# A first raw-Bass GNN kernel: two residual layers with gathers, one-hot aggregation matmuls, and per-engine loops under hand-written semaphores

A Trainium2 kernel in raw Bass, reviewed for correctness before it was run.

## The reference

~~~python
import numpy as np
import jax
import jax.numpy as jnp
def _softmax(x, axis=-1):
    return jax.nn.softmax(x, axis=axis)
def _gelu(x):
    return jax.nn.gelu(x, approximate=True)
def _silu(x):
    return jax.nn.silu(x)
def _sigmoid(x):
    return jax.nn.sigmoid(x)
def _layernorm(x, axis=-1, eps=1e-05):
    m = jnp.mean(x, axis=axis, keepdims=True)
    v = jnp.var(x, axis=axis, keepdims=True)
    return (x - m) / jnp.sqrt(v + eps)
def _scatter_add(tgt, idx, src, axis=0):
    return tgt.at[idx].add(src)
def _segment_sum(src, seg, n):
    return jax.ops.segment_sum(src, seg, n)
kernel_name = 'mk_gnn_preln_d2_gnn_r8_1de512'
def setup_inputs(seed: int=0):
    np.random.seed(seed)
    _w = jnp.asarray
    def _rec_inputs():
        import jax
        import jax.numpy as jnp
        _gk = jax.random.key(seed)
        x = -0.0005121 + 1.001 * jax.random.normal(jax.random.fold_in(_gk, 1), (6250, 64), jnp.float32)
        src = jax.random.randint(jax.random.fold_in(_gk, 2), (200000,), 0, 6250, jnp.int32)
        dst = jax.random.randint(jax.random.fold_in(_gk, 3), (200000,), 0, 6250, jnp.int32)
        _o = jnp.argsort(dst, stable=True)
        src = src[_o]
        dst = dst[_o]
        edge_type_32 = jax.random.randint(jax.random.fold_in(_gk, 13), (200000,), 0, 32, jnp.int32)
        edge_weight = jax.random.uniform(jax.random.fold_in(_gk, 14), (200000,), jnp.float32, 0.0, 0.999996)
        return (x, src, dst, edge_type_32, edge_weight)
    x, src, dst, edge_type_32, edge_weight = _rec_inputs()
    def _L0_gnn_setup():
        import jax, jax.numpy as jnp
        import numpy as np
        N = 6250
        E = 100000
        IN = 64
        OUT = 64
        R = 32
        B = 4
        key = jax.random.key(seed)
        ks = jax.random.split(key, 8)
        h = jax.random.normal(ks[0], (N, IN), dtype=jnp.float32)
        weight = jax.random.normal(ks[1], (B, IN, OUT), dtype=jnp.float32) * (1.0 / np.sqrt(IN))
        w_comp = jax.random.normal(ks[2], (R, B), dtype=jnp.float32) * (1.0 / np.sqrt(B))
        bias = jax.random.normal(ks[3], (OUT,), dtype=jnp.float32) * 0.02
        src = jax.random.randint(ks[4], (E,), 0, N)
        dst = jax.random.randint(ks[5], (E,), 0, N)
        etype = jax.random.randint(ks[6], (E,), 0, R)
        edge_norm = jax.random.uniform(ks[7], (E,), dtype=jnp.float32)
        return {'h': h, 'weight': weight, 'w_comp': w_comp, 'bias': bias, 'edge_norm': edge_norm, 'src': src, 'dst': dst, 'etype': etype}
    _L0_gnn_all = _L0_gnn_setup()
    _L0_gnn_in = {k: v for k, v in _L0_gnn_all.items() if k in ('weight', 'w_comp', 'bias')}
    del _L0_gnn_all
    def _L1_gnn_setup():
        import jax, jax.numpy as jnp
        import numpy as np
        N_NODES = 6250
        def _sage_conv(x, src, dst, W_l, b_l, W_r):
            msg = x[src]
            agg = jax.ops.segment_sum(msg, dst, num_segments=N_NODES)
            cnt = jax.ops.segment_sum(jnp.ones((src.shape[0],), x.dtype), dst, num_segments=N_NODES)
            mean = agg / jnp.maximum(cnt, 1.0)[:, None]
            return mean @ W_l + b_l + x @ W_r
        key = jax.random.key(seed)
        ks = jax.random.split(key, 8)
        d_in, hid, d_out = (64, 32, 64)
        E = 100000
        x = jax.random.normal(ks[0], (N_NODES, d_in), dtype=jnp.float32)
        edge_index = jax.random.randint(ks[1], (2, E), 0, N_NODES, dtype=jnp.int64)
        s1 = 1.0 / np.sqrt(d_in)
        s2 = 1.0 / np.sqrt(hid)
        W1_l = jax.random.normal(ks[2], (d_in, hid), dtype=jnp.float32) * s1
        W1_r = jax.random.normal(ks[3], (d_in, hid), dtype=jnp.float32) * s1
        b1 = jnp.zeros((hid,), jnp.float32)
        W2_l = jax.random.normal(ks[4], (hid, d_out), dtype=jnp.float32) * s2
        W2_r = jax.random.normal(ks[5], (hid, d_out), dtype=jnp.float32) * s2
        b2 = jnp.zeros((d_out,), jnp.float32)
        return {'x': x, 'edge_index': edge_index, 'W1_l': W1_l, 'b1': b1, 'W1_r': W1_r, 'W2_l': W2_l, 'b2': b2, 'W2_r': W2_r}
    _L1_gnn_all = _L1_gnn_setup()
    _L1_gnn_in = {k: v for k, v in _L1_gnn_all.items() if k in ('W1_l', 'b1', 'W1_r', 'W2_l', 'b2', 'W2_r')}
    del _L1_gnn_all
    return {'x': x, 'src': src, 'dst': dst, 'edge_type_32': edge_type_32, 'edge_weight': edge_weight, 'L0_gnn_weight': _L0_gnn_in['weight'], 'L0_gnn_w_comp': _L0_gnn_in['w_comp'], 'L0_gnn_bias': _L0_gnn_in['bias'], 'L1_gnn_W1_l': _L1_gnn_in['W1_l'], 'L1_gnn_b1': _L1_gnn_in['b1'], 'L1_gnn_W1_r': _L1_gnn_in['W1_r'], 'L1_gnn_W2_l': _L1_gnn_in['W2_l'], 'L1_gnn_b2': _L1_gnn_in['b2'], 'L1_gnn_W2_r': _L1_gnn_in['W2_r']}
def reference(x, src, dst, edge_type_32, edge_weight, L0_gnn_weight, L0_gnn_w_comp, L0_gnn_bias, L1_gnn_W1_l, L1_gnn_b1, L1_gnn_W1_r, L1_gnn_W2_l, L1_gnn_b2, L1_gnn_W2_r):
    import jax
    import jax.numpy as jnp
    def _L0_gnn_ref(h, weight, w_comp, bias, edge_norm, src, dst, etype):
        import jax, jax.numpy as jnp
        import numpy as np
        N = 6250
        E = 100000
        IN = 64
        OUT = 64
        R = 32
        B = 4
        coeff = w_comp[etype]
        h_src = h[src]
        msg_b = jnp.einsum('ei,bio->ebo', h_src, weight)
        msg = jnp.einsum('ebo,eb->eo', msg_b, coeff)
        msg = msg * edge_norm[:, None]
        agg = jax.ops.segment_sum(msg, dst, num_segments=N)
        return jax.nn.relu(agg + bias)
    def _L1_gnn_ref(x, edge_index, W1_l, b1, W1_r, W2_l, b2, W2_r):
        import jax, jax.numpy as jnp
        import numpy as np
        N_NODES = 6250
        def _sage_conv(x, src, dst, W_l, b_l, W_r):
            msg = x[src]
            agg = jax.ops.segment_sum(msg, dst, num_segments=N_NODES)
            cnt = jax.ops.segment_sum(jnp.ones((src.shape[0],), x.dtype), dst, num_segments=N_NODES)
            mean = agg / jnp.maximum(cnt, 1.0)[:, None]
            return mean @ W_l + b_l + x @ W_r
        src, dst = (edge_index[0], edge_index[1])
        h = jax.nn.relu(_sage_conv(x, src, dst, W1_l, b1, W1_r))
        return _sage_conv(h, src, dst, W2_l, b2, W2_r)
    edge_index = jnp.stack([src, dst])
    h = jnp.maximum(_layernorm(x, axis=-1), 0.0)
    x = x + _L0_gnn_ref(h, L0_gnn_weight, L0_gnn_w_comp, L0_gnn_bias, edge_weight, src, dst, edge_type_32)
    h = jnp.maximum(_layernorm(x, axis=-1), 0.0)
    x = x + _L1_gnn_ref(h, edge_index, L1_gnn_W1_l, L1_gnn_b1, L1_gnn_W1_r, L1_gnn_W2_l, L1_gnn_b2, L1_gnn_W2_r)
    return x
_drawn_inputs = setup_inputs
def setup_inputs(seed=0):
    import zlib
    import numpy as np
    out = dict(_drawn_inputs(seed))
    spreads = {'L1_gnn_b1': (0.0, 0.1), 'L1_gnn_b2': (0.0, 0.1)}
    factors = {'L0_gnn_bias': 7.095}
    for name, (base, spread) in spreads.items():
        noise = np.random.default_rng([zlib.crc32(name.encode()), seed]).standard_normal(out[name].shape)
        drawn = base * np.exp(spread * noise) if base else spread * noise
        out[name] = jnp.asarray(drawn.astype(out[name].dtype))
    for name, factor in factors.items():
        out[name] = (out[name] * factor).astype(out[name].dtype)
    return out
~~~

## The kernel

A first version; none has passed the check yet.

The kernel computes a relational basis-decomposition layer followed by a two-step SAGE layer, each behind a layer norm and ReLU. Edges are sorted by destination, so each group of 512 edges falls into a 32-node window. Source rows are gathered from a DRAM table, one-hot matmuls sum them into a PSUM window, and VectorE adds that window into a node-wide accumulator at a register-held base. The basis contraction and the SAGE projections then run per node on TensorE, and a column of ones carries the in-degree count.

~~~python
from contextlib import ExitStack
import concourse.bass as bass
from concourse import mybir
def gnn_kernel(nc, x, src, dst, etype, weight_e, w_basis, w_comp, bias,
               w1_l, b1, w1_r, w2_l, b2, w2_r, out):
    f32, bf16, i32, u32 = mybir.dt.float32, mybir.dt.bfloat16, mybir.dt.int32, mybir.dt.uint32
    ALU, ACT, AX = mybir.AluOpType, mybir.ActivationFunctionType, mybir.AxisListType.X
    P = 128
    N, D = x.shape
    E = src.shape[0]
    NB, NR = w_basis.shape[0], w_comp.shape[0]
    HID = w1_l.shape[1]
    EPS = 1e-5
    TPG = 4
    WIN = 32
    U = 8
    SUB = 128
    BLK = -(-E // (P * SUB))
    FULL_T = E // SUB
    REST = E - FULL_T * SUB
    GROUPS = -(-(-(-E // SUB)) // (TPG * U)) * U
    STEPS = GROUPS // U
    GB = P // TPG
    GALL = BLK * GB
    TALL = BLK * P
    NBLK = -(-N // P)
    NREST = N - (NBLK - 1) * P
    ACCW = NBLK * P + WIN
    XMAX = -(-N // WIN)
    XP = 125
    XN = N // XP
    CG = 14
    CHUNKS = GROUPS // CG
    TAILG = (FULL_T // TPG) % CG
    assert XP * XN == N and CHUNKS * CG == GROUPS and NR * TPG == P and D == 64
    tables = [nc.dram_tensor(f"table{k}", (N, D), f32).ap() for k in range(3)]
    meta_dram = nc.dram_tensor("meta_dram", (2, GALL), i32).ap()
    with ExitStack() as ctx:
        def sb(name, shape, dt):
            return ctx.enter_context(nc.sbuf_tensor(name, shape, dt))
        def sem(name):
            return ctx.enter_context(nc.semaphore(name))
        dst_rows = sb("dst_rows", [P, BLK, SUB], i32)
        src_rows = sb("src_rows", [P, BLK, SUB], i32)
        wgt_rows = sb("wgt_rows", [P, BLK, SUB], f32)
        edge_rows_f = sb("edge_rows_f", [P, 2, BLK, SUB], f32)
        dst_rows_f, src_rows_f = edge_rows_f[:, 0, :, :], edge_rows_f[:, 1, :, :]
        dst_rel = sb("dst_rel", [P, TALL], f32)
        src_cols = sb("src_cols", [P, TALL], f32)
        wgt_cols = sb("wgt_cols", [P, TALL], f32)
        coef = sb("coef", [P, GROUPS * TPG, NB], f32)
        low_high = sb("low_high", [P, 2, 16], f32)
        low_high_t = sb("low_high_t", [BLK, 2, GB], f32)
        meta_t = sb("meta_t", [BLK, 2, GB], i32)
        meta = sb("meta", [1, 2, GALL], i32)
        base_bc = sb("base_bc", [P, GALL], i32)
        shift = sb("shift", [P, XMAX], f32)
        shift_i = sb("shift_i", [P, XMAX], i32)
        types = sb("types", [P, 2, CG * SUB], i32)
        types_hot = sb("types_hot", [P, 2, CG * SUB], bf16)
        rel_i = sb("rel_i", [P, 1], i32)
        rel_of_p = sb("rel_of_p", [P, 1], f32)
        comp_f = sb("comp_f", [P, TPG * NB], f32)
        comp_r = sb("comp_r", [P, TPG * NB], f32)
        comp_parts = sb("comp_parts", [P, 3, TPG * NB], bf16)
        ident = sb("ident", [P, P], f32)
        iota_i = sb("iota_i", [P, WIN], i32)
        iota = sb("iota", [P, WIN], f32)
        idx = sb("idx", [P, U, TPG], i32)
        rows = sb("rows", [P, U, TPG, D], f32)
        hot = sb("hot", [P, 2, TPG, WIN], f32)
        wts = sb("wts", [P, 2, TPG, NB, WIN], f32)
        x_rel = sb("x_rel", [P, TPG], f32)
        x_hot = sb("x_hot", [P, TPG, WIN], f32)
        x_wts = sb("x_wts", [P, TPG, NB, WIN], f32)
        acc = sb("acc", [P, 2, ACCW], f32)
        node_rows_a = sb("node_rows_a", [P, XN, D], f32)
        xa = node_rows_a[0:XP, :, :]
        g_rows = node_rows_a[:, 0:NBLK, :]
        xc = sb("xc", [P, XN, D], f32)
        iota_pads = sb("iota_pads", [P, SUB], f32)
        xb = types[:, :, :].rearrange("p a n -> p (a n)").bitcast(f32)[:, 0:NBLK * D].rearrange(
            "p (b d) -> p b d", d=D)
        centred = edge_rows_f[:, :, :, :].rearrange("p a b e -> p (a b e)")[:, 0:NBLK * D].rearrange(
            "p (b d) -> p b d", d=D)
        stat = sb("stat", [P, 4, XN], f32)
        recip_cnt = sb("recip_cnt", [P, NBLK], f32)
        basis_sb = sb("basis_sb", [P, 2, D], f32)
        w1_sb = sb("w1_sb", [D, 2 * HID], f32)
        w2l_sb = sb("w2l_sb", [D, D], f32)
        w2r_sb = sb("w2r_sb", [HID, D], f32)
        bias_bc = sb("bias_bc", [P, D], f32)
        b1_bc = sb("b1_bc", [P, HID], f32)
        b2_bc = sb("b2_bc", [P, D], f32)
        ps = ctx.enter_context(nc.psum_tensor("ps", [P, 8, 512], f32))
        s_pad = sem("s_pad")
        s_dst = sem("s_dst")
        s_src = sem("s_src")
        s_wgt = sem("s_wgt")
        s_xa = sem("s_xa")
        s_comp = sem("s_comp")
        s_consts = sem("s_consts")
        s_types = [sem(f"s_types{n}") for n in range(2)]
        types_over = sem("types_over")
        s_xb = sem("s_xb")
        s_types_pad = sem("s_types_pad")
        pool_consts = sem("pool_consts")
        dve_step = sem("dve_step")
        rows_cast = sem("rows_cast")
        low_high_ready = sem("low_high_ready")
        low_high_tr = sem("low_high_tr")
        meta_ready = sem("meta_ready")
        meta_stored = sem("meta_stored")
        meta_back = sem("meta_back")
        tr_done = sem("tr_done")
        dst_copied = sem("dst_copied")
        cols_copied = sem("cols_copied")
        comp_ready = sem("comp_ready")
        hot_ready = sem("hot_ready")
        coef_mm = sem("coef_mm")
        coef_done = sem("coef_done")
        var_ready = sem("var_ready")
        std_ready = sem("std_ready")
        table_rows_ready = sem("table_rows_ready")
        table_stored = sem("table_stored")
        idx_ready = sem("idx_ready")
        slots_free = sem("slots_free")
        gathers_begun = sem("gathers_begun")
        gathered = [sem(f"gathered{u}") for u in range(U)]
        onehot_ready = sem("onehot_ready")
        wts_ready = sem("wts_ready")
        mm_done = sem("mm_done")
        psum_free = sem("psum_free")
        x_step = sem("x_step")
        x_wts_ready = sem("x_wts_ready")
        x_mm_done = sem("x_mm_done")
        sums_ready = sem("sums_ready")
        node_mm = sem("node_mm")
        node_in = sem("node_in")
        ps_read = sem("ps_read")
        s_out = sem("s_out")
        block = ctx.enter_context(nc.Block())
        def node_rows(dram, first, last):
            return dram[first * P:last * P, :].rearrange("(b p) d -> p b d", p=P)
        @block.sync
        def _(sp):
            sp.wait_ge(s_pad, 3)
            full = FULL_T // P
            for dram, tile, s in ((dst, dst_rows, s_dst), (src, src_rows, s_src), (weight_e, wgt_rows, s_wgt)):
                sp.dma_start(tile[:, 0:full, :],
                             dram[0:full * P * SUB].rearrange("(b p e) -> p b e", p=P, e=SUB)).then_inc(s, 16)
                left = FULL_T - full * P
                sp.dma_start(tile[0:left, full, :],
                             dram[full * P * SUB:FULL_T * SUB].rearrange("(p e) -> p e", e=SUB)).then_inc(s, 16)
                sp.dma_start(tile[left:left + 1, full, 0:REST],
                             dram[FULL_T * SUB:E].rearrange("(p e) -> p e", p=1)).then_inc(s, 16)
            sp.wait_ge(meta_ready, 1)
            for k in range(2):
                sp.dma_start(meta_dram[k, :].rearrange("(b g) -> b g", g=GB), meta_t[:, k, :]).then_inc(meta_stored, 16)
            sp.wait_ge(meta_stored, 32)
            sp.dma_start(meta[0:1, :, :], meta_dram.rearrange("(p k) g -> p k g", p=1)).then_inc(meta_back, 16)
            sp.dma_start(base_bc[:, :], meta_dram[0:1, :].to_broadcast([P, GALL])).then_inc(meta_back, 16)
            for c in range(CHUNKS):
                if c >= 2:
                    sp.wait_ge(hot_ready, c - 1)
                for t in range(TPG):
                    dst_t = types[t * NR:(t + 1) * NR, c % 2, :].rearrange("p (g e) -> p g e", e=SUB)
                    if c < CHUNKS - 1:
                        lo = c * CG * TPG * SUB
                        rows_t = etype[lo:lo + CG * TPG * SUB].rearrange("(a g t e) -> a t g e", a=1, t=TPG, e=SUB)
                        sp.dma_start(dst_t, rows_t[:, t, :, :].to_broadcast([NR, CG, SUB])).then_inc(s_types[c % 2], 16)
                        continue
                    if t == 0:
                        sp.wait_ge(s_types_pad, 1)
                    lo = c * CG * TPG * SUB
                    rows_t = etype[lo:lo + TAILG * TPG * SUB].rearrange("(a g t e) -> a t g e", a=1, t=TPG, e=SUB)
                    sp.dma_start(dst_t[:, 0:TAILG, :],
                                 rows_t[:, t, :, :].to_broadcast([NR, TAILG, SUB])).then_inc(s_types[c % 2], 16)
                    lo += (TAILG * TPG + t) * SUB
                    n = min(SUB, E - lo)
                    if n > 0:
                        sp.dma_start(dst_t[:, TAILG, 0:n],
                                     etype[lo:lo + n].rearrange("(a e) -> a e", a=1).to_broadcast([NR, n])
                                     ).then_inc(s_types[c % 2], 16)
            sp.wait_ge(types_over, 1)
            sp.dma_start(xb[:, 0:NBLK - 1, :], node_rows(x, 0, NBLK - 1)).then_inc(s_xb, 16)
            sp.dma_start(xb[0:NREST, NBLK - 1, :], x[(NBLK - 1) * P:N, :]).then_inc(s_xb, 16)
        tail_dmas = TPG + sum(E > ((CHUNKS - 1) * CG * TPG + TAILG * TPG + t) * SUB for t in range(TPG))
        @block.gpsimd
        def _(pool):
            pool.iota(iota_i[:, :], [[1, WIN]], base=0, channel_multiplier=0).then_inc(pool_consts, 1)
            pool.iota(rel_i[:, :], [[0, 1]], base=0, channel_multiplier=1).then_inc(pool_consts, 1)
            pool.iota(shift_i[:, :], [[-WIN, XMAX]], base=-WIN, channel_multiplier=0).then_inc(pool_consts, 1)
            pool.memset(ident[:, :], 0.0).then_inc(pool_consts, 1)
            pool.wait_ge(pool_consts, 4)
            pool.affine_select(out=ident[:, :], in_=ident[:, :], compare_op=ALU.not_equal, fill=1.0, base=0,
                               pattern=[[-1, P]], channel_multiplier=1).then_inc(pool_consts, 1)
            for k in range(3):
                pool.wait_ge(table_stored, (16, 48, 80)[k])
                with pool.Fori(0, STEPS) as it:
                    for u in range(U):
                        pool.wait_ge(idx_ready, it * U + (GROUPS * k + u + 1))
                        pool.wait_ge(slots_free, it * U + (GROUPS * k + u + 1))
                        pool.sem_inc(gathers_begun, 1)
                        for t in range(TPG):
                            pool.indirect_dma_start(
                                rows[:, u, t, :], None, tables[k],
                                bass.IndirectOffsetOnAxis(ap=idx[:, u, t:t + 1].bitcast(u32), axis=0),
                            ).then_inc(gathered[u], 16)
        @block.scalar
        def _(act):
            act.dma_start(xa[:, :, :], x.rearrange("(p j) d -> p j d", p=XP)).then_inc(s_xa, 16)
            act.wait_ge(s_pad, 4)
            for t in range(TPG):
                act.dma_start(comp_f[t * NR:(t + 1) * NR, t * NB:(t + 1) * NB], w_comp).then_inc(s_comp, 16)
            for b in range(NB):
                act.dma_start(basis_sb[(b // 2) * D:(b // 2 + 1) * D, b % 2, :], w_basis[b, :, :]).then_inc(s_consts, 16)
            act.dma_start(w1_sb[:, 0:HID], w1_l).then_inc(s_consts, 16)
            act.dma_start(w1_sb[:, HID:2 * HID], w1_r).then_inc(s_consts, 16)
            act.dma_start(w2l_sb[0:HID, :], w2_l).then_inc(s_consts, 16)
            act.dma_start(w2r_sb[:, :], w2_r).then_inc(s_consts, 16)
            for vec, tile, n in ((bias, bias_bc, D), (b1, b1_bc, HID), (b2, b2_bc, D)):
                act.dma_start(tile[:, :], vec.rearrange("(a n) -> a n", a=1).to_broadcast([P, n])).then_inc(s_consts, 16)
            act.wait_ge(var_ready, 1)
            act.activation(stat[0:XP, 3, :], stat[0:XP, 2, :], ACT.Sqrt).then_inc(std_ready, 1)
            act.wait_ge(table_rows_ready, 1)
            act.dma_start(tables[0].rearrange("(p j) d -> p j d", p=XP), xc[0:XP, :, :]).then_inc(table_stored, 16)
            for n in range(4, 12):
                tile = src_cols if n < 8 else wgt_cols
                q, w = (n % 4) * 512, min(512, TALL - (n % 4) * 512)
                act.wait_ge(tr_done, n + 1)
                act.activation(tile[:, q:q + w], ps[:, n % 6, 0:w], ACT.Copy).then_inc(cols_copied, 1)
            act.wait_ge(cols_copied, 8)
            for k in range(3):
                if k:
                    act.wait_ge(table_rows_ready, k + 1)
                    act.dma_start(node_rows(tables[k], 0, NBLK - 1), g_rows[:, 0:NBLK - 1, :]).then_inc(table_stored, 16)
                    act.dma_start(tables[k][(NBLK - 1) * P:N, :], g_rows[0:NREST, NBLK - 1, :]).then_inc(table_stored, 16)
                with act.Fori(0, STEPS) as it:
                    for u in range(U):
                        act.wait_ge(gathered[u], it * (16 * TPG) + 16 * TPG * STEPS * k)
                        act.activation(idx[:, u, :], src_cols[:, bass.ds(it * (U * TPG) + u * TPG, TPG)],
                                       ACT.Copy).then_inc(idx_ready, 1)
                if k == 0:
                    act.wait_ge(var_ready, 2)
                    act.activation(stat[:, 3, 0:NBLK], stat[:, 2, 0:NBLK], ACT.Sqrt).then_inc(std_ready, 1)
            act.wait_ge(table_rows_ready, 4)
            act.dma_start(node_rows(out, 0, NBLK - 1), g_rows[:, 0:NBLK - 1, :]).then_inc(s_out, 16)
            act.dma_start(out[(NBLK - 1) * P:N, :], g_rows[0:NREST, NBLK - 1, :]).then_inc(s_out, 16)
            act.wait_ge(s_out, 32)
        @block.vector
        def _(dve):
            steps = [0]
            def link(ins):
                steps[0] += 1
                ins.then_inc(dve_step, 1)
                dve.wait_ge(dve_step, steps[0])
            dve.memset(dst_rows[:, BLK - 1, :], -1).then_inc(s_pad, 1)
            dve.memset(src_rows[:, BLK - 1, :], 0).then_inc(s_pad, 1)
            dve.memset(wgt_rows[:, BLK - 1, :], 0.0).then_inc(s_pad, 1)
            dve.memset(w2l_sb[:, :], 0.0)
            dve.memset(comp_f[:, :], 0.0).then_inc(s_pad, 1)
            dve.memset(hot[:, :, :, :], 0.0)
            def norm(rows_in, mid, res, p, n, waits):
                st = stat[0:p, :, 0:n]
                link(dve.tensor_reduce(st[:, 0, :], rows_in, axis=AX, op=ALU.add))
                link(dve.tensor_scalar(st[:, 0, :], st[:, 0, :], 1.0 / D, None, ALU.mult))
                mean = st[:, 0, :].unsqueeze(2).to_broadcast([p, n, D])
                link(dve.tensor_tensor(mid, rows_in, mean, ALU.subtract))
                link(dve.tensor_tensor(res, mid, mid, ALU.mult))
                link(dve.tensor_reduce(st[:, 1, :], res, axis=AX, op=ALU.add))
                dve.tensor_scalar(st[:, 2, :], st[:, 1, :], 1.0 / D, EPS, ALU.mult, ALU.add).then_inc(var_ready, 1)
                dve.wait_ge(std_ready, waits)
                link(dve.reciprocal(st[:, 1, :], st[:, 3, :]))
                scale = st[:, 1, :].unsqueeze(2).to_broadcast([p, n, D])
                return dve.scalar_tensor_tensor(out=res, in0=mid, scalar=0.0, in1=scale, op0=ALU.max, op1=ALU.mult)
            dve.wait_ge(s_xa, 16)
            mid = acc[0:XP, 0, 0:XN * D].rearrange("p (j d) -> p j d", d=D)
            link(norm(xa, mid, xc[0:XP, :, :], XP, XN, 1))
            dve.nop().then_inc(table_rows_ready, 1)
            dve.memset(acc[:, :, :], 0.0)
            dve.wait_ge(s_dst, 48)
            link(dve.tensor_copy(dst_rows_f[:, :, :], dst_rows[:, :, :]))
            dve.wait_ge(s_src, 48)
            link(dve.tensor_copy(src_rows_f[:, :, :], src_rows[:, :, :]))
            dve.engine_nop().then_inc(rows_cast, 1)
            link(dve.tensor_reduce(low_high[:, 1, 0:BLK], dst_rows_f[:, :, :], axis=AX, op=ALU.max))
            last = dst_rows_f[:, BLK - 1, :]
            pads = iota_pads[:, :]
            link(dve.tensor_scalar(pads, last, 0.0, 1.0e6, ALU.is_lt, ALU.mult))
            link(dve.tensor_tensor(pads, pads, last, ALU.add))
            dve.tensor_reduce(low_high[:, 0, 0:BLK - 1], dst_rows_f[:, 0:BLK - 1, :], axis=AX, op=ALU.min)
            link(dve.tensor_reduce(low_high[:, 0, BLK - 1:BLK], pads, axis=AX, op=ALU.min))
            dve.engine_nop().then_inc(low_high_ready, 1)
            dve.wait_ge(low_high_tr, 1)
            tr = ps[0:BLK, 6, 0:2 * P].rearrange("b (k g t) -> b k g t", k=2, t=TPG)
            dve.tensor_reduce(low_high_t[:, 0, :], tr[:, 0, :, :], axis=AX, op=ALU.min)
            link(dve.tensor_reduce(low_high_t[:, 1, :], tr[:, 1, :, :], axis=AX, op=ALU.max))
            link(dve.tensor_scalar(low_high_t[:, 0, :], low_high_t[:, 0, :], float(N - 1), None, ALU.min))
            link(dve.tensor_tensor(low_high_t[:, 1, :], low_high_t[:, 1, :], low_high_t[:, 0, :], ALU.subtract))
            link(dve.tensor_scalar(low_high_t[:, 1, :], low_high_t[:, 1, :], 0.0, None, ALU.max))
            link(dve.tensor_copy(meta_t[:, :, :], low_high_t[:, :, :]))
            dve.tensor_single_scalar(meta_t[:, 1, :], meta_t[:, 1, :], WIN.bit_length() - 1,
                                     ALU.logical_shift_right).then_inc(meta_ready, 1)
            dve.wait_ge(pool_consts, 5)
            dve.tensor_copy(iota[:, :], iota_i[:, :])
            dve.tensor_copy(shift[:, :], shift_i[:, :])
            link(dve.tensor_single_scalar(rel_i[:, :], rel_i[:, :], NR - 1, ALU.bitwise_and))
            link(dve.tensor_copy(rel_of_p[:, :], rel_i[:, :]))
            for n in range(4):
                q, w = n * 512, min(512, TALL - n * 512)
                dve.wait_ge(tr_done, n + 1)
                dve.tensor_copy(dst_rel[:, q:q + w], ps[:, n % 6, 0:w]).then_inc(dst_copied, 1)
            dve.wait_ge(dst_copied, 4)
            dve.wait_ge(meta_back, 32)
            by_group = dst_rel[:, :].rearrange("p (g t) -> p g t", t=TPG)
            link(dve.tensor_tensor(by_group, by_group,
                                   base_bc[:, :].unsqueeze(2).to_broadcast([P, GALL, TPG]), ALU.subtract))
            dve.wait_ge(s_comp, 16 * TPG)
            link(dve.tensor_copy(comp_parts[:, 0, :], comp_f[:, :]))
            link(dve.tensor_tensor(comp_r[:, :], comp_f[:, :], comp_parts[:, 0, :], ALU.subtract))
            link(dve.tensor_copy(comp_parts[:, 1, :], comp_r[:, :]))
            link(dve.tensor_tensor(comp_r[:, :], comp_r[:, :], comp_parts[:, 1, :], ALU.subtract))
            dve.tensor_copy(comp_parts[:, 2, :], comp_r[:, :]).then_inc(comp_ready, 1)
            dve.wait_ge(cols_copied, 8)
            for c in range(CHUNKS):
                n = c // 2
                more = 16 * (TPG * n if c < CHUNKS - 1 else TPG * n + tail_dmas - TPG)
                dve.wait_ge(s_types[c % 2], more + 16 * TPG)
                if c >= 2:
                    dve.wait_ge(coef_mm, c - 1)
                dve.tensor_scalar(types_hot[:, c % 2, :], types[:, c % 2, :], rel_of_p[:, 0:1], None,
                                  ALU.is_equal).then_inc(hot_ready, 1)
                if c == CHUNKS - 3:
                    dve.wait_ge(hot_ready, c + 1)
                    dve.memset(types[:, (CHUNKS - 1) % 2, :], -1).then_inc(s_types_pad, 1)
                for d in ([c - 1] if c else []) + ([c] if c == CHUNKS - 1 else []):
                    dve.wait_ge(coef_mm, d + 1)
                    tiles = slice(d * CG * TPG, (d + 1) * CG * TPG)
                    dve.tensor_tensor(coef[:, tiles, :],
                                      ps[:, 6 + d % 2, 0:CG * TPG * NB].rearrange("p (t b) -> p t b", b=NB),
                                      wgt_cols[:, tiles].unsqueeze(2).to_broadcast([P, CG * TPG, NB]),
                                      ALU.mult).then_inc(coef_done, 1)
            dve.wait_ge(coef_done, CHUNKS)
            dve.memset(xb[:, NBLK - 1, :], 0.0).then_inc(types_over, 1)
            dve.nop().then_inc(slots_free, U)
            iota_w = iota[:, :].unsqueeze(1).to_broadcast([P, TPG, WIN])
            def weigh(into, hots, cf):
                return dve.tensor_tensor(into, hots.unsqueeze(2).to_broadcast([P, TPG, NB, WIN]),
                                         cf.unsqueeze(3).to_broadcast([P, TPG, NB, WIN]), ALU.mult)
            x_done = dve.alloc_register("dve_x_done")
            x_steps = dve.alloc_register("dve_x_steps")
            x_base = dve.alloc_register("dve_x_base")
            prev = dve.alloc_register("dve_prev_base")
            dve.reg_mov(x_done, 0)
            dve.reg_mov(x_steps, 0)
            regs = [dve.alloc_register(f"dve_meta{n}") for n in range(2 * U)]
            def aggregate(k):
                parts, nb = (P, 2) if k == 0 else (D, 1)
                dve.reg_mov(prev, 0)
                dve.memset(ps[:, 1, 0:2 * WIN], 0.0).then_inc(psum_free, 1 if k == 0 else 0) if k == 0 else \
                    link(dve.memset(ps[:, 1, 0:2 * WIN], 0.0))
                def add_sums(slot, base, i_expr):
                    into = acc[0:parts, 0:nb, bass.ds(base, WIN)]
                    dve.wait_ge(mm_done, i_expr + GROUPS * k)
                    dve.wait_ge(psum_free, i_expr + (GROUPS + 1) * k + 1)
                    dve.tensor_tensor(into, into, ps[0:parts, slot, 0:nb * WIN].rearrange("p (b w) -> p b w", w=WIN),
                                      ALU.add).then_inc(psum_free, 1)
                with dve.Fori(0, STEPS) as it:
                    dve.load(regs[0:U], meta[0:1, 0, bass.ds(it * U, U)])
                    dve.load(regs[U:2 * U], meta[0:1, 1, bass.ds(it * U, U)])
                    for u in range(U):
                        i = it * U + u
                        tile0 = it * (U * TPG) + u * TPG
                        extra = dve.snap(regs[U + u], min_val=0, max_val=XMAX - 1)
                        rel = dst_rel[:, bass.ds(tile0, TPG)]
                        cf = coef[:, bass.ds(tile0, TPG), :]
                        dve.tensor_tensor(hot[:, u % 2, :, :], iota_w, rel.unsqueeze(2).to_broadcast([P, TPG, WIN]),
                                          ALU.is_equal).then_inc(onehot_ready if k == 0 else wts_ready, 1)
                        with dve.If(extra > 0):
                            dve.reg_mov(x_base, regs[u])
                            with dve.Fori(0, extra) as j:
                                dve.tensor_scalar(x_rel[:, :], rel, shift[:, bass.ds(j, 1)], None,
                                                  ALU.add).then_inc(x_step, 1)
                                dve.wait_ge(x_step, dve.snap(x_steps) + 1)
                                ins = dve.tensor_tensor(x_hot[:, :, :], iota_w,
                                                        x_rel[:, :].unsqueeze(2).to_broadcast([P, TPG, WIN]),
                                                        ALU.is_equal)
                                if k == 0:
                                    ins.then_inc(x_step, 1)
                                    dve.wait_ge(x_step, dve.snap(x_steps) + 2)
                                    weigh(x_wts[:, :, :, :], x_hot[:, :, :], cf).then_inc(x_wts_ready, 1)
                                else:
                                    ins.then_inc(x_wts_ready, 1)
                                dve.reg_add(x_base, x_base, WIN)
                                into = acc[0:parts, 0:nb,
                                           bass.ds(dve.snap(x_base, min_val=0, max_val=ACCW - WIN), WIN)]
                                dve.wait_ge(x_mm_done, dve.snap(x_done) + 1)
                                dve.wait_ge(psum_free, i + (GROUPS + 1) * k + 1)
                                dve.tensor_tensor(into, into,
                                                  ps[0:parts, 2, 0:nb * WIN].rearrange("p (b w) -> p b w", w=WIN),
                                                  ALU.add).then_inc(x_step, 1)
                                dve.reg_add(x_done, x_done, 1)
                                dve.reg_add(x_steps, x_steps, 3 if k == 0 else 2)
                                dve.wait_ge(x_step, dve.snap(x_steps))
                        if k == 0:
                            dve.wait_ge(onehot_ready, i + 1)
                            weigh(wts[:, u % 2, :, :, :], hot[:, u % 2, :, :], cf).then_inc(wts_ready, 1)
                        add_sums((u + 1) % 2, dve.snap(prev, min_val=0, max_val=N - 1), i)
                        dve.reg_mov(prev, regs[u])
                add_sums(1, dve.snap(prev, min_val=0, max_val=N - 1), GROUPS)
                dve.wait_ge(psum_free, (GROUPS + 1) * (k + 1) + 1)
                dve.nop().then_inc(sums_ready, 1)
            def banks(width, p=P):
                return ps[0:p, 0:-(-NBLK // 8), :].rearrange("p k (b d) -> p (k b) d", d=D)[:, 0:NBLK, 0:width]
            def per_node(v, w):
                return v.unsqueeze(2).to_broadcast([P, NBLK, w])
            def per_feature(v, w):
                return v.unsqueeze(1).to_broadcast([P, NBLK, w])
            def transposed(n, p, into):
                for q in range(-(-NBLK // 4)):
                    w = min(4, NBLK - 4 * q) * P
                    dve.wait_ge(node_mm, n + q + 1)
                    dve.tensor_copy(into[:, q * 512:q * 512 + w], ps[0:p, q % 8, 0:w]).then_inc(ps_read, 1)
            NQ = -(-NBLK // 4)
            xb_v, g_v, xc_v = xb[:, :, :], g_rows, xc[:, 0:NBLK, :]
            aggregate(0)
            dve.wait_ge(s_consts, 16 * (NB + 4 + 3))
            dve.wait_ge(s_xb, 32)
            dve.wait_ge(node_mm, 1)
            link(dve.tensor_tensor(xc_v, banks(D), per_feature(bias_bc[:, :], D), ALU.add))
            link(dve.scalar_tensor_tensor(out=xb_v, in0=xc_v, scalar=0.0, in1=xb_v, op0=ALU.max, op1=ALU.add))
            link(norm(xb_v, centred, xc_v, P, NBLK, 2))
            dve.nop().then_inc(node_in, 1)
            transposed(1, D, acc[0:D, 1, 0:NBLK * P])
            dve.wait_ge(ps_read, NQ)
            dve.memset(acc[0:D, 0, :], 0.0)
            dve.nop().then_inc(node_in, 1)
            dve.wait_ge(node_mm, 2 + NQ)
            link(dve.memset(g_v[:, :, HID:D], 0.0))
            link(dve.memset(g_v[:, :, HID:HID + 1], 1.0))
            link(dve.tensor_copy(g_v[:, :, 0:HID], banks(HID)))
            dve.nop().then_inc(table_rows_ready, 1)
            right1 = xc_v[:, :, 0:HID]
            link(dve.tensor_tensor(right1, banks(2 * HID)[:, :, HID:2 * HID], per_feature(b1_bc[:, :], HID), ALU.add))
            aggregate(1)
            dve.wait_ge(node_mm, 3 + NQ)
            link(dve.tensor_scalar(recip_cnt[:, :].unsqueeze(2), banks(HID + 1)[:, :, HID:HID + 1], 1.0, None, ALU.max))
            link(dve.reciprocal(recip_cnt[:, :], recip_cnt[:, :]))
            hid = g_v[:, :, 0:HID]
            link(dve.tensor_tensor(hid, banks(HID), per_node(recip_cnt[:, :], HID), ALU.mult))
            link(dve.tensor_tensor(hid, hid, right1, ALU.add))
            link(dve.tensor_scalar(hid, hid, 0.0, None, ALU.max))
            dve.nop().then_inc(table_rows_ready, 1)
            dve.nop().then_inc(node_in, 1)
            transposed(3 + NQ, HID, acc[0:HID, 1, 0:NBLK * P])
            dve.wait_ge(ps_read, 2 * NQ)
            dve.memset(acc[0:D, 0, :], 0.0)
            dve.nop().then_inc(node_in, 1)
            dve.wait_ge(node_mm, 4 + 2 * NQ)
            link(dve.tensor_tensor(xb_v, xb_v, banks(D), ALU.add))
            link(dve.tensor_tensor(xb_v, xb_v, per_feature(b2_bc[:, :], D), ALU.add))
            aggregate(2)
            dve.wait_ge(node_mm, 5 + 2 * NQ)
            dve.wait_ge(table_stored, 80)
            link(dve.tensor_tensor(g_v, banks(D), per_node(recip_cnt[:, :], D), ALU.mult))
            link(dve.tensor_tensor(g_v, g_v, xb_v, ALU.add))
            dve.nop().then_inc(table_rows_ready, 1)
        @block.tensor
        def _(pe):
            pe.wait_ge(pool_consts, 5)
            pe.wait_ge(low_high_ready, 1)
            for k in range(2):
                ins = pe.transpose(ps[0:BLK, 6, k * P:(k + 1) * P], low_high[:, k, 0:BLK], ident[:, :])
            ins.then_inc(low_high_tr, 1)
            pe.wait_ge(rows_cast, 1)
            for n in range(12):
                tile = (dst_rows_f, src_rows_f, wgt_rows)[n // 4]
                if n == 8:
                    pe.wait_ge(s_wgt, 48)
                if 6 <= n < 10:
                    pe.wait_ge(dst_copied, n - 5)
                elif n >= 10:
                    pe.wait_ge(cols_copied, n - 9)
                for b in range(4 * (n % 4), min(4 * (n % 4) + 4, BLK)):
                    ins = pe.transpose(ps[:, n % 6, (b % 4) * P:(b % 4 + 1) * P], tile[:, b, :], ident[:, :])
                ins.then_inc(tr_done, 1)
            pe.wait_ge(comp_ready, 1)
            for c in range(CHUNKS):
                pe.wait_ge(hot_ready, c + 1)
                if c >= 2:
                    pe.wait_ge(coef_done, c - 1)
                for g in range(CG):
                    for part in range(3):
                        ins = pe.matmul(ps[:, 6 + c % 2, g * TPG * NB:(g + 1) * TPG * NB],
                                        types_hot[:, c % 2, g * SUB:(g + 1) * SUB], comp_parts[:, part, :],
                                        start=part == 0, stop=part == 2)
                ins.then_inc(coef_mm, 1)
            x_seen = pe.alloc_register("pe_x_seen")
            pe.reg_mov(x_seen, 0)
            regs = [pe.alloc_register(f"pe_extra{n}") for n in range(U)]
            def products(slot, hots, weights, k, u):
                for t in range(TPG):
                    if k:
                        ins = pe.matmul(ps[0:D, slot, 0:WIN], rows[:, u, t, :], hots[:, t, :],
                                        start=t == 0, stop=t == TPG - 1)
                        continue
                    for half in range(2):
                        ins = pe.matmul(ps[half * D:(half + 1) * D, slot, 0:2 * WIN], rows[:, u, t, :],
                                        weights[:, t, 2 * half:2 * half + 2, :].rearrange("p b w -> p (b w)"),
                                        start=t == 0, stop=t == TPG - 1)
                return ins
            def aggregate(k):
                with pe.Fori(0, STEPS) as it:
                    pe.load(regs, meta[0:1, 1, bass.ds(it * U, U)])
                    for u in range(U):
                        i = it * U + u
                        extra = pe.snap(regs[u], min_val=0, max_val=XMAX - 1)
                        pe.wait_ge(gathered[u], it * (16 * TPG) + 16 * TPG * (STEPS * k + 1))
                        with pe.If(extra > 0):
                            with pe.Fori(0, extra):
                                pe.wait_ge(x_wts_ready, pe.snap(x_seen) + 1)
                                products(2, x_hot[:, :, :], x_wts[:, :, :, :], k, u).then_inc(x_mm_done, 1)
                                pe.reg_add(x_seen, x_seen, 1)
                        pe.wait_ge(wts_ready, i + (GROUPS * k + 1))
                        pe.wait_ge(psum_free, i + ((GROUPS + 1) * k + 1))
                        products(u % 2, hot[:, u % 2, :, :], wts[:, u % 2, :, :, :], k, u).then_inc(mm_done, 1)
                        pe.wait_ge(mm_done, i + (GROUPS * k + 1))
                        pe.sem_inc(slots_free, 1)
            def from_sums(wide, rhs):
                for b in range(NBLK):
                    for h in range(len(rhs)):
                        k_rows = rhs[h].shape[0]
                        ins = pe.matmul(ps[:, b // 8, (b % 8) * D:(b % 8) * D + wide],
                                        acc[0:k_rows, h, b * P:(b + 1) * P], rhs[h],
                                        start=h == 0, stop=h == len(rhs) - 1)
                ins.then_inc(node_mm, 1)
            def transposes(tile, wide, read_before):
                for b in range(NBLK):
                    if b % 4 == 0 and b // 4 >= 8:
                        pe.wait_ge(ps_read, read_before + b // 4 - 7)
                    ins = pe.transpose(ps[0:wide, b // 4 % 8, (b % 4) * P:(b % 4 + 1) * P], tile[:, b, 0:wide],
                                       ident[:, :])
                    if b % 4 == 3 or b == NBLK - 1:
                        ins.then_inc(node_mm, 1)
            def from_transposed(p, rhs):
                for b in range(NBLK):
                    ins = pe.matmul(ps[:, b // 8, (b % 8) * D:(b % 8 + 1) * D], acc[0:p, 1, b * P:(b + 1) * P], rhs,
                                    start=True, stop=True)
                ins.then_inc(node_mm, 1)
            NQ = -(-NBLK // 4)
            pe.wait_ge(meta_back, 32)
            pe.wait_ge(s_consts, 16 * (NB + 4 + 3))
            aggregate(0)
            pe.wait_ge(sums_ready, 1)
            from_sums(D, [basis_sb[:, 0, :], basis_sb[:, 1, :]])
            pe.wait_ge(node_in, 1)
            transposes(xc, D, 0)
            pe.wait_ge(node_in, 2)
            from_transposed(D, w1_sb[:, :])
            aggregate(1)
            pe.wait_ge(sums_ready, 2)
            from_sums(HID + 1, [ident[0:D, 0:HID + 1]])
            pe.wait_ge(node_in, 3)
            transposes(g_rows, HID, NQ)
            pe.wait_ge(node_in, 4)
            from_transposed(HID, w2r_sb[:, :])
            aggregate(2)
            pe.wait_ge(sums_ready, 3)
            from_sums(D, [w2l_sb[:, :]])
_INS = ['x', 'src', 'dst', 'edge_type_32', 'edge_weight', 'L0_gnn_weight', 'L0_gnn_w_comp', 'L0_gnn_bias',
        'L1_gnn_W1_l', 'L1_gnn_b1', 'L1_gnn_W1_r', 'L1_gnn_W2_l', 'L1_gnn_b2', 'L1_gnn_W2_r']
def kernel(**inputs):
    import numpy as _np
    import concourse.bacc as _bacc
    from concourse import mybir as _mybir
    from concourse.bass_utils import run_bass_kernel_spmd as _run
    nc = _bacc.Bacc("TRN2", target_bir_lowering=False, num_devices=1)
    arrays, args = {}, []
    for name in _INS:
        a = _np.ascontiguousarray(inputs[name])
        arrays[f"in_{name}"] = a
        args.append(nc.dram_tensor(f"in_{name}", a.shape, _mybir.dt.from_np(a.dtype), kind="ExternalInput").ap())
    args.append(nc.dram_tensor("out_0", tuple(inputs['x'].shape), _mybir.dt.float32, kind="ExternalOutput").ap())
    gnn_kernel(nc, *args)
    r = _run(nc, [arrays], core_ids=[0])
    return r.results[0]["out_0"]
~~~

## The check

The check is the build for the chip, then a run in the instruction-level simulator with its race detector on. The run must end, and the outputs must be finite and agree with the reference within bounds. The ways it can end:

A. it passes
B. a data race: two accesses to the same memory (SBUF, PSUM or DRAM) that nothing orders, a PSUM bank conflict among them
C. a semaphore race: a wait that different increments can meet, or an increment or clear that is not ordered with a wait and can change what the wait sees
D. deadlock or hang: instructions wait on each other for ever, whether the build finds the cycle, the simulator stops, or the run times out
E. NaN or inf turns up in an output or on the way
F. wrong values: finite, but they differ from the reference by more than the check allows
G. a read of memory that was never written or still holds another tile's data, or an access out of bounds
H. the build refuses the kernel: no space, an operand or instruction that the hardware rules do not allow, or a check of the builder such as low-precision accumulation
I. the chip stops the program with an error

## The review, before the run

**Sizes.** E=200000 gives FULL_T=1562, REST=64, BLK=13, GROUPS=392, STEPS=49, CHUNKS=28, TAILG=12, NBLK=49 and ACCW=6304. All asserts hold. The SBUF tensors add up to about 199 KiB per partition, against roughly 208 KiB usable (SBUF page of the Trainium skill). `xb` needs 3136 words of the 3584 in `types`. `centred` needs 3136 of the 3328 in `edge_rows_f`.

**Gather ring.** Pool waits `slots_free >= i+1`. DVE grants 8 and PE adds one per finished group, so slot u is rewritten only after group i-8 is done. PE's first increment depends on a gather that DVE's grant allowed, so the two incrementers are ordered. `gathered[u]` takes four DMAs of 16 per trip. Every wait is a multiple of 64, and the next four cannot be issued until ACT has written `idx` and PE has released `rows`.

**PSUM slots 0 and 1.** The memset makes `psum_free` 1, and each `add_sums` adds one, so a pass adds 393. PE's group i waits `i + (GROUPS + 1) * k + 1`, which means the window from group i-2 in that bank has been read. For k>0, group 0 passes this wait at once. It is still held by `wts_ready >= 392k+1`, which comes from a `hot` write after DVE's linked `right1` or `xb` reads of the banks.

**`hot` and `wts` double buffers.** Before group i, DVE has waited `mm_done >= i-1`, so group i-2 has finished reading. Each accumulator update in `add_sums` waits for the previous one in `add_sums` through `psum_free`.

**Interleaved halves.** The `half` 0 and 1 accumulations share a bank, but they write partitions 0–63 and 64–127. The start flag clears bits per bank and 32-partition quadrant (PSUM page of the Trainium skill), so neither erases the other. All other start groups in a bank run one after another.

**Edge types.** `s_types[1]` receives 13*4+7=59 DMAs, and the last wait is 16*(55+4). The -1 fill at chunk 25 waits for `hot_ready` 26, and SP waits for `s_types_pad`. `types_over` follows `coef_done` 28, so overlaying `xb` is safe.

**Transposes and node phases.** Banks n%6 are reused behind `dst_copied` n-5 and `cols_copied` n-9. `node_mm` reaches 1, 14, 15, 16, 29, 30 and 31, which matches every DVE wait. `ps_read` waits of q-7 protect the eight-bank ring. `table_stored` reaches 16, 48 and 80.

**Padding.** Padded destinations are -1, so `rel` is negative and never matches `iota`. Padded weights and types give a zero coefficient. An all-padding group gets base 6249, and 6249+32 fits ACCW. Rows 106–127 of the last node block are zeroed in `xb` and stay finite.

**Extra windows.** The average degree is 32, so 512 edges span about 16 nodes and `extra` is 0 throughout. That branch must build but does not run on this data.

**Maths.** The three-part bf16 split of `w_comp` keeps the coefficients at about fp32. The `acc` layout (half*64+i, b%2) matches `basis_sb`. mean(h)@W1_l is formed as sum(h@W1_l)/count. `w2l_sb` rows 32–63 are zero, so the count column drops out.

**Same-engine hazards.** Dependent DVE steps use `link` or an explicit wait. A few instructions, such as the `w2l_sb` memset, rely on a later instruction's increment covering them. That is sound with in-order completion on the engine.

**Buffer reuse.** `xc`, `g_rows` and `edge_rows_f` are overwritten only behind `link` or after a chain that ends in `mm_done`, `node_mm`, `cols_copied` or `table_stored`.

**Least trusted.** The dynamic part of `aggregate` on DVE deserves the least trust. It has twenty named registers, `load` through a register-offset slice, a `shift[:, bass.ds(j, 1)]` pointer scalar and nested `If`/`Fori`. `dve.nop().then_inc(slots_free, U)`, an increment of 8, could also meet a builder rule. Apart from "compute semaphores by 1" in the skill's key constraints, no rule on the skill pages plainly forbids any of these.

Chances: A 0.58, B 0.10, C 0.05, D 0.05, E 0.02, F 0.05, G 0.03, H 0.11, I 0.01.

Forecast: A

## The result

The version passed the check.

## Why

The check passed, and the counts in the code explain why. No earlier try or ablated run is shown, so each slip below is reasoned from the code and not run.

**Gather slots.** `rows[:, u, t, :]` is rewritten only after `pool.wait_ge(slots_free, it * U + (GROUPS * k + u + 1))`. VectorE grants 8 with `dve.nop().then_inc(slots_free, U)`. TensorE adds one per group, after `pe.wait_ge(mm_done, i + (GROUPS * k + 1))`. Group i therefore needs group i-8 finished, which is the previous user of the slot. A grant of 9 would have let a gather write a slot while matmuls read it.

**Gather semaphores.** Each slot has its own `gathered[u]`, raised by 64 per trip. The next four gathers cannot start until TensorE has waited for the full 64. One semaphore for all slots could have reached a wait's value through another slot's completions.

**PSUM windows.** TensorE's group i writes bank `u % 2`; VectorE's `add_sums((u + 1) % 2, ...)` reads group i-1 in the other bank. `pe.wait_ge(psum_free, i + ((GROUPS + 1) * k + 1))` means the add that read group i-2 is done. One pass adds 393, which is 392 groups plus the final add, and the first memset adds 1. So pass 1 starts at 394, exactly what its group 0 waits for. A stride of `GROUPS` instead of `GROUPS + 1` would have made the later passes' waits one add too weak per pass. Between a write and a read of one bank there would then be only VectorE's program order behind `wts_ready`.

**Change of phase.** Group 0 of a later pass passes its `psum_free` wait at once. What holds it is `wts_ready`: the `hot` write that raises it comes after linked reads such as `right1`. Without those links, only in-order completion on VectorE would keep bank 0 from being overwritten while the projection is read from it.

**Two halves in one bank.** Both halves in `products` start a group in one bank, but the outputs are partitions 0–63 and 64–127. The PSUM page of the Trainium skill says the start clears bits per bank and 32-partition quadrant, so neither half loses its partial sums. Placing the halves in different columns of the same partitions would have lost sums.

**Same-engine order.** The VectorE page of the Trainium skill says program order does not make a read after a write safe. `link` raises and waits `dve_step` with a Python count. It is called only in unrolled code; the loop body uses loop-indexed waits or registers. A `link` inside `Fori` would have waited for one fixed value on every trip.

**Edge types.** `types[:, 1, :]` gets 59 DMAs, and the last wait is 16·59. The -1 fill follows `hot_ready` 26, and SP waits `s_types_pad`. `xb` is laid over `types` only after `coef_done` reaches 28.

**Overlaid node buffers.** The last writes to `g_v` follow `dve.wait_ge(table_stored, 80)`, and the `hid` writes follow pass-1 gathers that themselves waited for `table_stored` 48. The first writes replace only `xa`, whose reads in `norm` are linked.

**Values.** Padded destinations stay at -1 and match no `iota` entry once the base is subtracted. An all-padding group gets base 6249, and 6249+32 is below 6304.

**Not settled.** Average degree is 32, so 512 edges span about 16 nodes. By that count `extra` is zero and the extra-window branch built but was not run. Its register counts and its use of bank 2 are therefore not confirmed by values. The margin to the error bounds is not shown either.

## On a chip

The simulator pass leaves open the accuracy of the two `ACT.Sqrt` norms: the ScalarE page of the Trainium skill measures sqrt errors of up to 58 ULP on trn2 for inputs in [1,2) and warns of a loose budget, and nothing shown says whether the simulator models that. It also leaves open real timing of the register-driven loops and gathers, and the extra-window branch, for which nothing is shown.

## The review in hindsight

The forecast of A was right. A step that supports it well was counting `psum_free` across passes and then asking what holds group 0 of a later pass: "It is still held by `wts_ready >= 392k+1`". That closes a place where the obvious wait passes at once. The `slots_free` waits of a later pass's first eight groups also pass at once; Pool's `table_stored` wait ahead of the loop and the `idx_ready` waits hold those gathers.

The gather ring and the 59 type DMAs were worked out in numbers in the same way. The quadrant argument for the two halves was tied to a stated rule.

Two points were thinner. "That is sound with in-order completion on the engine" was asserted without a cited rule or a list of the instructions that lean on it. The place named least trusted was feared mainly for a build refusal, at 0.11; the build accepted the registers, the dynamic slices and the increment of 8.

The review reckoned from the average degree that the extra-window branch does not run on this data; if so, the pass does not vouch for its arithmetic.

## What to carry to other kernels

When semaphores keep counting over several passes of a loop, compute the value at the end of each pass and compare it with the first wait of the next. If that wait passes at once, find the other line that holds the instruction. When two accumulations are open at once in a PSUM bank, check whether they lie in different 32-partition quadrants, because on trn2 a starting matmul clears the written bits over the bank in every quadrant it writes. A branch that the check's data never enters has been built but not tested.
